# A change to a kernel

A Trainium2 kernel in raw Bass. Each change is traced through the code before it is run; then its result is given, and at the end why.

## The inputs

From the reference program:

~~~python
kernel_name = 'mk_seq_preln_d1_jaxref_r8_3473b1'
~~~

The reference program's inputs, by name, type and shape:

~~~text
L0_attn_tokens: float32 [16, 256, 128]
L0_attn_Wqg: float32 [128, 1280]
L0_attn_Wkv: float32 [128, 1280]
L0_attn_Wout: float32 [1024, 128]
L0_ffn_gate_kernel: float32 [128, 16]
L0_ffn_gate_bias: float32 [16]
L0_ffn_w_gate: float32 [16, 128, 64]
L0_ffn_w_up: float32 [16, 128, 64]
L0_ffn_w_down: float32 [16, 64, 128]
L0_ffn_sw_gate: float32 [128, 128]
L0_ffn_sw_up: float32 [128, 128]
L0_ffn_sw_down: float32 [128, 128]
~~~

## The kernel

This version passes the check below. Parts that the changes do not touch are left out, as marked.

~~~python
from contextlib import ExitStack
import concourse.bass as bass
from concourse import mybir
F32 = mybir.dt.float32
F32R = mybir.dt.float32r
I32 = mybir.dt.int32
ALU = mybir.AluOpType
ACT = mybir.ActivationFunctionType
AX = mybir.AxisListType
P = 128
EPS_LN = 1e-5
INV_EPS = 1e12
MIN_NORM2 = 1e-24
RSQRT_MAGIC = 1597463007.0
SCALE = 2.5
SENTINEL = -2.0e38
def kernel_body(nc, tokens, Wqg, Wkv, Wout, gate_kernel, gate_bias,
                               w_gate, w_up, w_down, sw_gate, sw_up, sw_down, out):
    B, N, D = tokens.shape
    E, _, M = w_gate.shape
    T = N // P
    DV = 64
    H = Wout.shape[0] // DV
    DK = Wqg.shape[1] // H - DV
    NP = H // 2
    EC = E // 2
    FC = EC + 1
    NG = 4
    EG = E // NG
    TOP_K = 4
    HK = H * DK
    HV = H * DV
    SLOTS = NP
    assert D == P and T == 2 and DK == 16 and 2 * M == P and 2 * DV == P and H == E == 16 and FC == 9
    SKIP = ("-", "skip", 0)
    FILL = [
# ... lines 37 to 46 left out
    ENDS = {
# ... lines 48 to 59 left out
    def fill(s):
        return ENDS.get(s, FILL)
    def order(s):
        return [job for slot in fill(s) for job in slot]
    assert all(len(plan) == SLOTS and sum(len(slot) for slot in plan) % 4 == 0 for plan in (FILL, *ENDS.values()))
    OFFSET = {"L": 2, "P": 1, "N": 1, "A": 0, "O": -1, "F": -2, "D": -3}
    JOBS = {"xT": 1, "qk": 2, "v": 4, "g": 4, "ones": 1, "nT": 1, "rT": 1, "rB": 4, "y": 2,
            "x2T": 1, "lg": 1, "gu": FC, "cT": 1, "cB": 4, "y2": 2}
    def stages(s):
        on = {k for k, d in OFFSET.items() if k != "N" and 0 <= s + d < B}
        return on | {"N"} if on & {"P", "O"} else on
    FIRST_STEP, LAST_STEP = -2, B + 2
    with ExitStack() as ctx:
        def sb(name, shape, dt=F32):
            return ctx.enter_context(nc.sbuf_tensor(name, shape, dt))
        def sem(name):
            return ctx.enter_context(nc.semaphore(name))
        wqk = [sb(f"wqk_{k}", [P, 2 * HK], F32R) for k in ("hi", "lo")]
        wv = [sb(f"wv_{k}", [P, HV], F32R) for k in ("hi", "lo")]
        wg = [sb(f"wg_{k}", [P, HV], F32R) for k in ("hi", "lo")]
        weg = [sb(f"weg_{k}", [P, FC * P], F32R) for k in ("hi", "lo")]
        weu = [sb(f"weu_{k}", [P, FC * P], F32R) for k in ("hi", "lo")]
# ... lines 82 to 84 left out
        bias = sb("bias", [P, E])
# ... lines 86 to 90 left out
        lower = sb("lower", [P, NG, NG])
        RAW = 2 * (HK + HV) + 2 * FC * P
        big = sb("big", [P, max(RAW, 3 * NP * N)])
        a2 = big[:, 0:NP * N].rearrange("p (c n) -> p c n", n=N)
        aw = [big[:, q * NP * N:(q + 1) * NP * N].rearrange("p (c n) -> p c n", n=N) for q in (1, 2)]
        raw_experts = 3 * NP * N - 2 * FC * P
        assert 2 * (HK + HV) <= raw_experts and 2 * NP * N - N <= raw_experts
        x_in = [sb(f"x_in{q}", [P, T, D]) for q in range(2)]
        x_res = [sb(f"x_res{q}", [P, T, D]) for q in range(2)]
        xn = sb("xn", [P, T, D])
# ... lines 101 to 104 left out
        qk_rows = [nc.dram_tensor(f"qk_rows{q}", [2 * 2 * NP * 2 * DK, N], F32, kind="Internal").ap() for q in range(2)]
        v = [sb(f"v{m}", [P, T, HV]) for m in range(3)]
        wt = [sb(f"wt{q}", [P, NP, N]) for q in range(2)]
        r = [sb(f"r{k}", [P, 2 * N]) for k in range(2)]
        p = [sb(f"p{k}", [P, 2 * N]) for k in range(4)]
        rs = sb("rs", [P, T, 2, H])
# ... lines 111 to 113 left out
        x1 = [sb(f"x1_{q}", [P, T, D]) for q in range(2)]
        n2row = sb("n2row", [P, N])
        xn2 = sb("xn2", [P, T, D])
        x2t = xn2[:].rearrange("p t d -> p (t d)")
        x2h, x2l = sb("x2h", [P, N], F32R), sb("x2l", [P, N], F32R)
        it = sb("it", [P, FC, N])
        cs = sb("cs", [P, T, 2, E])
        o_sb = sb("o_sb", [P, T, D])
        def norm_tiles(name, n):
            return {k: sb(f"{name}_{k}", [P, n]) for k in ("m", "y", "t")}
        st1, mv1 = sb("st1", [P, T, 6]), sb("mv1", [P, T, 2])
        st2, mv2 = sb("st2", [P, T, 6]), sb("mv2", [P, T, 2])
        minus_half = sb("minus_half", [P, 1])
        var1, rstd1 = sb("var1", [P, T]), sb("rstd1", [P, T])
        var2, rstd2 = sb("var2", [P, T]), sb("rstd2", [P, T])
        NS = T * H
        nt = norm_tiles("norms", NS + T * H)
        ss = nt["m"]
        ssv = ss[:, 0:NS].rearrange("p (t h) -> p t h", t=T)
        rnv = nt["y"][:, 0:NS].rearrange("p (t h) -> p t h", t=T)
        ssqk = sb("ssqk", [P, T, 2 * H])
        n2, rn2 = ss[:, NS:], nt["y"][:, NS:]
        rk2, vs = sb("rk2", [P, T, H]), sb("vs", [P, T, H])
        rq2 = [sb(f"rq2_{q}", [P, T, H]) for q in range(2)]
        nn, bound = sb("nn", [P, T * H]), sb("bound", [P, T * H])
        th, sc = sb("th", [P, T * E]), sb("sc", [P, T * E])
        pairs, gsum = sb("pairs", [P, T * NG, 6]), sb("gsum", [P, T * NG])
        gt, eq = sb("gt", [P, T, NG, NG]), sb("eq", [P, T, NG, NG])
        rank = sb("rank", [P, T * NG])
        EB = E + 8
        cand, repl = sb("cand", [P, T, EB]), sb("repl", [P, T, EB])
        top = sb("top", [P, T, 8])
        chosen = sb("chosen", [P, T, E])
        den, comb = sb("den", [P, T]), sb("comb", [P, T, E])
        split_hi = sb("split_hi", [P, T, H], F32R)
        carrier, carrier2 = sb("carrier", [P, 1]), sb("carrier2", [1, 1])
        ps_s = [ctx.enter_context(nc.psum_tensor(f"ps_s{k}", [P, 512], F32)) for k in range(2)]
        ps_a = [ctx.enter_context(nc.psum_tensor(f"ps_a{k}", [P, 512], F32)) for k in range(2)]
        ps_f = [ctx.enter_context(nc.psum_tensor(f"ps_f{k}", [P, 512], F32)) for k in range(4)]
        bank = {}
        def place_banks(s):
            bank.clear()
            bank.update({job[1:]: ps_f[n % 4] for n, job in enumerate(order(s)) if job != SKIP})
# ... lines 157 to 161 left out
        w_hi, w_lo = sem("w_hi"), sem("w_lo")
        done = {k: sem(f"{k}_done") for k in JOBS}
        read = {k: sem(f"{k}_read") for k in JOBS}
        scores_done, values_done = sem("scores_done"), sem("values_done")
        relu_done, probs_done = sem("relu_done"), sem("probs_done")
        a2_done, aw_done = sem("a2_done"), sem("aw_done")
        ln1_ready, xh_ready, rstd1_ready, rstd2_ready = sem("ln1_ready"), sem("xh_ready"), sem("rstd1_ready"), sem("rstd2_ready")
# ... lines 169 to 172 left out
        n_ready, tanh_n, r_ready = sem("n_ready"), sem("tanh_n"), sem("r_ready")
        ln2_ready, x2h_ready = sem("ln2_ready"), sem("x2h_ready")
        silu_done, c_ready = sem("silu_done"), sem("c_ready")
        ch_l, ch_p, ch_o, ch_n, ch_f = (sem(f"ch_{k}") for k in "lponf")
        ch_norms = sem("ch_norms")
        block = ctx.enter_context(nc.Block())
        def run_flat(step):
            for s in range(FIRST_STEP, LAST_STEP + 1):
                place_banks(s)
                step(s, s % 2, stages(s), s)
        def wait(eng, semaphore, value):
            if not isinstance(value, int) or value > 0:
                eng.wait_ge(semaphore, value)
        def broadcast(ap, shape, at):
            return ap.unsqueeze(at).broadcast_to(shape)
        QK_LOADS = 12 * 16
        def squares_at(j):
            return sq[:, (j % 2) * 512:(j % 2 + 1) * 512]
        @block.sync
        def _(sp):
            def load_x(b, q):
                sp.dma_start(x_in[q][:], tokens[b].rearrange("(t p) d -> p t d", p=P)).then_inc(x_loaded[q], 16)
            load_x(0, 0)
            sp.dma_start(big[:, 0:HK + HV], Wqg).then_inc(w_loaded[0], 16)
# ... lines 197 to 210 left out
            def store_qk(b, q):
                wait(sp, qk_loaded[q], (b - q) * (QK_LOADS // 2))
                rows = qk_rows[q].rearrange("(l p) n -> p l n", p=P)
                sp.dma_start(rows, qk_parts[:].rearrange("p l a c n -> p (l a c) n").bitcast(F32))\
                  .then_inc(qk_stored[q], 16)
# ... lines 216 to 228 left out
            def step(s, q, on, at):
                if "D" in on:
                    sp.wait_ge(read["y2"], (s - 2) * 2)
                    sp.dma_start(out[s - 3].rearrange("(t p) d -> p t d", p=P), o_sb[:])\
                      .then_inc(out_stored, 16)
                if "A" in on:
                    wait(sp, read["y"], 2 * (s - 1))
                    sp.dma_start(x_res[q][:], tokens[s].rearrange("(t p) d -> p t d", p=P)).then_inc(x_back[q], 16)
                if "L" in on:
                    b = s + 2
                    if b + 2 < B:
                        sp.wait_ge(ln1_ready, b + 1)
                        load_x(b + 2, q)
                    sp.wait_ge(read["qk"], 2 * b + 2)
                    store_qk(b, q)
                    sp.wait_ge(qk_stored[q], (b - q) * 8 + 16)
                    wait(sp, scores_done, 16 * (b - 1))
                    load_qk(q)
# ... lines 247 to 252 left out
            def built(ins):
                n[0] += 1
                ins.then_inc(consts_pool, 1)
                pool.wait_ge(consts_pool, n[0])
# ... lines 257 to 278 left out
            def root(dst, src, ready):
                pool.tensor_tensor(dst[:], src[:], minus_half[:].broadcast_to([P, T]), ALU.pow).then_inc(ready, 1)
            def step(s, q, on, at):
                for k in range(SLOTS):
                    if "A" in on:
                        for h in (2 * k, 2 * k + 1):
                            wait(pool, values_done, 8 * s + (h - 4) // 2 + 1)
                            pool.wait_ge(relu_done, 16 * s + h + 1)
                            pool.tensor_tensor(p[h % 4][:], r[h % 2][:], r[h % 2][:], ALU.mult).then_inc(probs_done, 1)
                    if k == 1 and "L" in on:
                        pool.wait_ge(ch_l, 3 * (s + 3))
                        root(rstd1, var1, rstd1_ready)
                    if k == 1 and at == FIRST_STEP:
                        tables()
                    if k == 6 and "O" in on:
                        pool.wait_ge(ch_n, 3 * s)
                        root(rstd2, var2, rstd2_ready)
                    if "P" in on:
                        b = s + 1
                        if k in (4, 5, 6, 7):
                            t, half = divmod(k - 4, 2)
                            pool.wait_ge(vs_ready, b + 1)
                            pool.wait_ge(read["v"], 4 * b + k - 3)
                            view = v[b % 3][:, t, half * 512:(half + 1) * 512].rearrange("p (h d) -> p h d", d=DV)
                            scale = vs[:, t, half * NP:(half + 1) * NP]
                            pool.tensor_tensor(view, view, broadcast(scale, [P, NP, DV], 2), ALU.mult)\
                                .then_inc(v_normed, 1)
            run_flat(step)
        @block.tensor
        def _(pe):
            pe.wait_ge(consts_pool, 3)
            weights = {"qk": 2, "v": 3, "g": 4, "gu": 6, "lg": 7, "y": 7, "y2": 7}
            def three(dst, stat, mov):
                pe.matmul(dst, stat[0], mov[0], start=True, stop=False)
                pe.matmul(dst, stat[0], mov[1], start=False, stop=False)
                return pe.matmul(dst, stat[1], mov[0], start=False, stop=True)
# ... lines 315 to 409 left out
            def scores(b, q, k):
                if k == 0:
                    pe.wait_ge(qk_loaded[q], (b - q) * (QK_LOADS // 2) + QK_LOADS)
                for t in range(T):
                    for e in range(2):
                        if t == 0:
                            wait(pe, relu_done, 16 * b + 2 * k + e - 1)
                        rows = slice(64 * e, 64 * e + 64)
                        last = pe.matmul(ps_s[e][:, t * N:(t + 1) * N],
                                         qkt[q][rows, 1, k, t * P:(t + 1) * P], qkt[q][rows, 0, k, :],
                                         start=True, stop=True)
                        if t == T - 1:
                            last.then_inc(scores_done, 1)
            def step(s, q, on, at):
                if at == FIRST_STEP + 1:
                    pe.wait_ge(consts_pool, 12)
                    pe.wait_ge(consts_dve, 3)
                n = 0
                for k in range(SLOTS):
                    for stage, kind, j in fill(at)[k]:
                        if stage in on:
                            wait_for_bank(n, s, at)
                            filler(stage, kind, j, s, q, on, at)
                        n += 1
                    if k < SLOTS - 1:
                        if "A" in on:
                            scores(s, q, k + 1)
                    elif "A" in stages(at + 1):
                        scores(s + 1, 1 - q, 0)
                    if "A" in on:
                        wait(pe, aw_done, 8 * s + k - 1)
                        if k == 0:
                            pe.wait_ge(v_normed, 4 * s + 4)
                        for t in range(T):
                            for e in range(2):
                                h = 2 * k + e
                                if t == 0:
                                    pe.wait_ge(probs_done, 16 * s + h + 1)
                                last = pe.matmul(ps_a[k % 2][64 * e:64 * e + 64, 0:N],
                                                 v[s % 3][:, t, h * DV:(h + 1) * DV], p[h % 4][:, t * N:(t + 1) * N],
                                                 start=(t == 0), stop=(t == T - 1))
                        last.then_inc(values_done, 1)
            run_flat(step)
        @block.scalar
        def _(act):
# ... lines 455 to 460 left out
            def heads(w, c):
                return w.rearrange("p (h c) -> p h c", c=c)
# ... lines 463 to 465 left out
            def value_weights():
                act.activation(heads(wv[0][:], DV), kv[:, :, DK:], ACT.Copy).then_inc(w_hi, 1)
                act.activation(heads(wg[0][:], DV), gq[:, :, DK:], ACT.Copy).then_inc(w_hi, 1)
                act.wait_ge(consts_dve, 3)
            def expert_weights():
                act.wait_ge(w_loaded[1], 32)
                act.activation(weg[0][:], big[:, base:base + FC * P], ACT.Copy).then_inc(w_hi, 1)
                act.wait_ge(w_loaded[2], 32)
                act.activation(weu[0][:], big[:, base + FC * P:base + 2 * FC * P], ACT.Copy).then_inc(w_hi, 1)
            def gates(j, s, q):
                b = s + 1
                dst = wt[1 - q][:, 2 * j:2 * j + 2, :]
                act.wait_ge(read["g"], 4 * b + j + 1)
                act.activation(dst, dst, ACT.Tanh).then_inc(gate_ready, 1)
            def evacuate(stage, kind, j, s, q):
# ... lines 481 to 495 left out
                elif kind == "v":
                    if j == 0:
                        wait(act, values_done, 8 * (b - 2))
                    act.wait_ge(done[kind], count)
                    act.activation(v[b % 3][:, j // 2, (j % 2) * 512:(j % 2 + 1) * 512], ps[:], ACT.Copy)
                    wait(act, sums_done, 4 * b + j - 1)
                    act.activation(squares_at(j), ps[:], ACT.Square).then_inc(read[kind], 1)
                elif kind == "g":
                    if j == 0:
                        wait(act, aw_done, 8 * (b - 1))
                    act.wait_ge(done[kind], count)
                    dst = wt[pq][:, 2 * j:2 * j + 2, :]
                    act.activation(dst, ps[:].rearrange("p (c n) -> p c n", n=N), ACT.Silu).then_inc(read[kind], 1)
                elif kind == "ones":
                    act.wait_ge(done[kind], count)
                    act.activation(n2row[:], ps[:, 0:N], ACT.Copy).then_inc(read[kind], 1)
                elif kind in ("rT", "cT"):
                    spread, uses = (rt, "rB") if kind == "rT" else (ct, "cB")
                    wait(act, done[uses], 4 * b)
                    act.wait_ge(done[kind], count)
                    act.activation(spread[0:2 * H, :], ps[0:2 * H, 0:N], ACT.Copy).then_inc(read[kind], 1)
                elif kind == "x2T":
                    wait(act, done["gu"], FC * b)
                    act.wait_ge(done[kind], count)
                    act.activation(x2t, ps[:, 0:N], ACT.Copy)
                    act.activation(x2h[:], ps[:, 0:N], ACT.Copy).then_inc(x2h_ready, 1)
                elif kind == "lg":
                    act.wait_ge(done[kind], count)
                    act.activation(th[:], ps[:, 0:T * E], ACT.Tanh, scale=0.5).then_inc(read[kind], 1)
                elif kind == "gu":
                    if j == 0:
                        wait(act, done["y2"], 2 * b)
                    act.wait_ge(done[kind], count)
                    act.activation(it[:, j, :], ps[:, 0:N], ACT.Silu).then_inc(silu_done, 1)
            def step(s, q, on, at):
                for k in range(SLOTS):
                    if "A" in on:
                        for h in (2 * k, 2 * k + 1):
                            wait(act, probs_done, 16 * s + h - 1)
                            act.wait_ge(scores_done, 16 * s + h + 1)
                            act.activation(r[h % 2][:], ps_s[h % 2][:], ACT.Relu).then_inc(relu_done, 1)
                    if ("A" in on and k > 0) or ("O" in on and k == 0):
                        pair, b = (k - 1, s) if k > 0 else (NP - 1, s - 1)
                        if pair == 0:
                            wait(act, done["ones"], s + 2)
                            if at == 0:
                                act.wait_ge(w_lo, 4)
                        act.wait_ge(values_done, 8 * b + pair + 1)
                        act.activation(a2[:, pair, :], ps_a[pair % 2][:, 0:N], ACT.Square).then_inc(a2_done, 1)
                    if at == -1 and k == 4:
                        expert_weights()
                    for stage, kind, j in fill(at)[k]:
                        if stage in on:
                            evacuate(stage, kind, j, s, q)
                        if (kind, j) == ("qk", 1) and at == FIRST_STEP:
                            value_weights()
                        if (kind, j) == ("gu", 0 if at == B else 4) and "O" in on:
                            act.wait_ge(n_ready, s)
                            act.activation(nn[:], nn[:], ACT.Tanh).then_inc(tanh_n, 1)
                    for stage, kind, j in fill(at)[k - 1] if k > 0 else ():
                        if kind == "g" and stage in on:
                            gates(j, s, q)
            run_flat(step)
        @block.vector
        def _(dve):
            class Chain:
                def __init__(self, semaphore, per, b):
                    self.semaphore, self.per, self.b, self.n = semaphore, per, b, 0
                def __call__(self, ins, apart=False):
                    self.n += 1
                    assert self.n <= self.per
                    ins.then_inc(self.semaphore, 1)
                    dve.wait_ge(self.semaphore, self.b * self.per + self.n)
                    if apart:
                        dve.memset(carrier[:], 0.0)
                def end(self):
                    assert self.n == self.per, self.n
            def seed(link, tiles):
                m, y = tiles["m"][:], tiles["y"][:]
                link(dve.tensor_single_scalar(y.bitcast(I32), m.bitcast(I32), 1, ALU.logical_shift_right))
                link(dve.tensor_scalar(y.bitcast(I32), y.bitcast(I32), -1.0, RSQRT_MAGIC, ALU.mult, ALU.add))
            def newton(link, tiles):
                m, y, t = tiles["m"][:], tiles["y"][:], tiles["t"][:]
                link(dve.tensor_tensor(t, m, y, ALU.mult))
                link(dve.scalar_tensor_tensor(out=t, in0=t, scalar=-0.5, in1=y, op0=ALU.mult, op1=ALU.mult))
                link(dve.scalar_tensor_tensor(out=y, in0=t, scalar=1.5, in1=y, op0=ALU.add, op1=ALU.mult))
            NORM_OPS, P_OPS, O_OPS, F_OPS = 11, 2, 4, 17
            def row_stats(link, x, st, mv, var):
                for t in range(T):
                    last = dve.bn_stats(st[:, t, :], x[:, t, :])
                link(last, apart=True)
                for t in range(T):
                    last = dve.bn_aggr(mv[:, t, :], st[:, t, :])
                link(last)
                link(dve.tensor_scalar(var[:], mv[:, :, 1], EPS_LN, None, ALU.add))
            def normed_rows(x, mv, rstd, dst, ready):
                for t in range(T):
                    last = dve.tensor_scalar(dst[:, t, :], x[:, t, :], mv[:, t, 0:1],
                                             rstd[:, t:t + 1], ALU.subtract, ALU.mult)
                last.then_inc(ready, 1)
            n = [0]
            def built(ins):
                n[0] += 1
                ins.then_inc(consts_dve, 1)
                dve.wait_ge(consts_dve, n[0])
# ... lines 601 to 615 left out
            def rest(k, w, raw, c):
                dve.wait_ge(w_hi, k)
                lo, hi = w[1], w[0]
                if c:
                    lo, hi = lo.rearrange("p (h c) -> p h c", c=c), hi.rearrange("p (h c) -> p h c", c=c)
                dve.tensor_tensor(lo, raw, hi.bitcast(F32), ALU.subtract).then_inc(w_lo, 1)
            def query_key_weights():
                rest(1, [w[:, 0:HK] for w in wqk], gq[:, :, 0:DK], DK)
                rest(2, [w[:, HK:2 * HK] for w in wqk], kv[:, :, 0:DK], DK)
            def value_weights():
                rest(3, [w[:] for w in wv], kv[:, :, DK:], DV)
                rest(4, [w[:] for w in wg], gq[:, :, DK:], DV)
                dve.wait_ge(w_lo, 4)
                dve.wait_ge(consts_pool, 12)
                built(dve.tensor_copy(sel[:], selraw))
            def expert_weights():
                rest(5, [w[:] for w in weg], big[:, base:base + FC * P], 0)
                rest(6, [w[:] for w in weu], big[:, base + FC * P:base + 2 * FC * P], 0)
                dve.wait_ge(c_loaded, 80)
                dve.tensor_scalar(bias[:], bias[:], 0.5, None, ALU.add).then_inc(w_lo, 1)
            def low_parts(j, b):
                dve.wait_ge(qk_squared, 2 * b + j + 1)
                dve.tensor_tensor(qk_parts[:, 1, j, :, :], bank[("qk", j)][:].rearrange("p (c n) -> p c n", n=N),
                                  qk_parts[:, 0, j, :, :].bitcast(F32), ALU.subtract).then_inc(read["qk"], 1)
            def sums(j, b):
                t, half = divmod(j, 2)
                dve.wait_ge(read["v"], 4 * b + j + 1)
                dve.tensor_reduce(ssv[:, t, half * NP:(half + 1) * NP],
                                  squares_at(j).rearrange("p (h d) -> p h d", d=DV), AX.X, ALU.add)\
                   .then_inc(sums_done, 1)
            def head_sums(P_on, O_on, s):
                dve.wait_ge(done["nT"], s + 2)
                sums = bank[("nT", 0)][:, 0:T * 3 * H].rearrange("p (t h) -> p t h", t=T)
                if O_on:
                    last = dve.tensor_copy(n2.rearrange("p (t h) -> p t h", t=T), sums[:, :, 0:H])
                if P_on:
                    last = dve.tensor_scalar(ssqk[:], sums[:, :, H:3 * H], MIN_NORM2, None, ALU.max)
                last.then_inc(read["nT"], 1)
            def norms_start(link, P_on, O_on, s):
                if P_on:
                    dve.wait_ge(sums_done, 4 * s + 8)
                dve.wait_ge(read["nT"], s + 2)
                seed(link, nt)
            def head_norms(link, b, c):
                c = c[:].rearrange("p t h -> p (t h)")
                link(dve.tensor_tensor(nn[:], n2, rn2, ALU.mult))
                dve.tensor_tensor(nn[:], nn[:], c, ALU.mult).then_inc(n_ready, 1)
                link(dve.scalar_tensor_tensor(out=bound[:], in0=c, scalar=INV_EPS, in1=rn2, op0=ALU.mult, op1=ALU.min))
                dve.wait_ge(n_ready, b + 1)
            def value_scales(link, b, c):
                link(dve.tensor_scalar(rnv, rnv, INV_EPS, None, ALU.min))
                dve.reciprocal(c[:], ssqk[:, :, 0:H])
                link(dve.reciprocal(rk2[:], ssqk[:, :, H:2 * H]))
                wait(dve, v_normed, 4 * b)
                dve.tensor_tensor(vs[:], rnv, rk2[:], ALU.mult).then_inc(vs_ready, 1)
            def head_scales(link, b):
                dve.wait_ge(tanh_n, b + 1)
                link(dve.tensor_tensor(nn[:], nn[:], bound[:], ALU.mult))
                split(link, rs, nn[:].rearrange("p (t h) -> p t h", t=T), r_ready)
            def split(link, dst, src, ready):
                link(dve.tensor_copy(split_hi[:], src))
                dve.tensor_copy(dst[:, :, 0, :], split_hi[:].bitcast(F32))
                dve.tensor_tensor(dst[:, :, 1, :], src, split_hi[:].bitcast(F32), ALU.subtract).then_inc(ready, 1)
            def route_scores(link, b):
                dve.wait_ge(read["lg"], b + 1)
                link(dve.scalar_tensor_tensor(out=sc[:].rearrange("p (t e) -> p t e", t=T),
                                              in0=th[:].rearrange("p (t e) -> p t e", t=T), scalar=0.5,
                                              in1=broadcast(bias[:], [P, T, E], 1), op0=ALU.mult, op1=ALU.add))
                s4 = sc[:].rearrange("p (g e) -> p g e", e=EG)
                dve.tensor_tensor(pairs[:, :, 0:3], s4[:, :, 0:3], s4[:, :, 1:4], ALU.add)
                dve.tensor_tensor(pairs[:, :, 3:5], s4[:, :, 0:2], s4[:, :, 2:4], ALU.add)
                link(dve.tensor_tensor(pairs[:, :, 5:6], s4[:, :, 0:1], s4[:, :, 3:4], ALU.add))
                link(dve.tensor_reduce(gsum[:], pairs[:], AX.X, ALU.max))
            def route_groups(link):
                s4 = sc[:].rearrange("p (g e) -> p g e", e=EG)
                gs = gsum[:].rearrange("p (t g) -> p t g", t=T)
                other, own = broadcast(gs, [P, T, NG, NG], 2), broadcast(gs, [P, T, NG, NG], 3)
                dve.tensor_tensor(gt[:], other, own, ALU.is_gt)
                link(dve.tensor_tensor(eq[:], other, own, ALU.is_equal))
                link(dve.tensor_tensor(eq[:], eq[:], broadcast(lower[:], [P, T, NG, NG], 1), ALU.mult))
                link(dve.tensor_tensor(gt[:], gt[:], eq[:], ALU.add))
                link(dve.tensor_reduce(rank[:].rearrange("p (t g) -> p t g", t=T), gt[:], AX.X, ALU.add))
                for t in range(T):
                    out = cand[:, t, 0:E].rearrange("p (g e) -> p g e", e=EG)
                    kept = broadcast(rank[:, t * NG:(t + 1) * NG], [P, NG, EG], 2)
                    last = dve.scalar_tensor_tensor(out=out, in0=kept, scalar=2.0, in1=s4[:, t * NG:(t + 1) * NG, :],
                                                    op0=ALU.is_lt, op1=ALU.mult)
                link(last)
            def route_experts(link, b):
# ... lines 705 to 710 left out
                    last = dve.match_replace(repl[:, t, :], top[:, t, :], cand[:, t, :], 0.0)
                link(last)
                link(dve.tensor_tensor(chosen[:], cand[:, :, 0:E], repl[:, :, 0:E], ALU.subtract))
                link(dve.tensor_reduce(den[:], chosen[:], AX.X, ALU.add))
                link(dve.tensor_scalar(den[:], den[:], 1e-20, None, ALU.add))
                link(dve.reciprocal(den[:], den[:]))
                link(dve.scalar_tensor_tensor(out=comb[:], in0=chosen[:], scalar=SCALE,
                                              in1=broadcast(den[:], [P, T, E], 2), op0=ALU.mult, op1=ALU.mult))
                split(link, cs, comb[:], c_ready)
            def step(s, q, on, at):
                pq = 1 - q
                O, F = "O" in on, "F" in on
# ... lines 723 to 725 left out
                if F:
                    link_f = Chain(ch_f, F_OPS, fb)
                def gate_up(cs):
                    for c in cs:
                        dve.wait_ge(silu_done, FC * fb + c + 1)
                        dve.tensor_tensor(it[:, c, :], bank[("gu", c)][:, N:2 * N], it[:, c, :], ALU.mult)\
                           .then_inc(read["gu"], 1)
                def scale_heads(js):
                    for j in js:
                        dve.wait_ge(done["rB"], 4 * b + j + 1)
                        dve.wait_ge(aw_done, 8 * b + 8)
                        part = aw[pq][:, 2 * j:2 * j + 2, :]
                        dve.tensor_tensor(part, bank[("rB", j)][:].rearrange("p (c n) -> p c n", n=N), part, ALU.mult)\
                           .then_inc(read["rB"], 1)
                def scale_hidden(js):
                    for j in js:
                        dve.wait_ge(read["gu"], FC * fb + 2 * j + 2)
                        dve.wait_ge(done["cB"], 4 * fb + j + 1)
                        part = it[:, 2 * j:2 * j + 2, :]
                        dve.tensor_tensor(part, bank[("cB", j)][:].rearrange("p (c n) -> p c n", n=N), part,
                                          ALU.mult).then_inc(read["cB"], 1)
                def output_rows(ts=(0, 1)):
                    db = s - 3
                    wait(dve, out_stored, 16 * db)
                    for t in ts:
                        dve.wait_ge(done["y2"], 2 * db + t + 1)
                        dve.tensor_tensor(o_sb[:, t, :], bank[("y2", t)][:, 0:D], x1[pq][:, t, :], ALU.add)\
                           .then_inc(read["y2"], 1)
# ... lines 754 to 762 left out
                def gated_heads(k):
                    if ("A" in on and k > 0) or (O and k == 0):
                        pair, ab, ap = (k - 1, s, q) if k > 0 else (NP - 1, b, pq)
                        dve.wait_ge(a2_done, 8 * ab + pair + 1)
                        dve.wait_ge(gate_ready, 4 * ab + pair // 2 + 1)
                        if pair == 0:
                            wait(dve, done["y"], 2 * (s - 1))
                        dve.tensor_tensor(aw[ap][:, pair, :], ps_a[pair % 2][:, 0:N], wt[ap][:, pair, :], ALU.mult)\
                           .then_inc(aw_done, 1)
                def head_norm_roots():
                    norms_start(link_norms, P_on, O, s)
                    for _ in range(3):
                        newton(link_norms, nt)
                def residual_row(t):
                    dve.wait_ge(done["y"], 2 * b + t + 1)
                    dve.tensor_tensor(x1[pq][:, t, :], bank[("y", t)][:, 0:D], x_res[pq][:, t, :], ALU.add)\
                       .then_inc(read["y"], 1)
                def second_norm():
                    wait(dve, done["lg"], b)
                    dve.wait_ge(rstd2_ready, b + 1)
                    normed_rows(x1[pq], mv2, rstd2, xn2, ln2_ready)
                def low_rows():
                    dve.wait_ge(x2h_ready, b + 1)
                    dve.tensor_tensor(x2l[:], bank[("x2T", 0)][:, 0:N], x2h[:].bitcast(F32), ALU.subtract)\
                       .then_inc(read["x2T"], 1)
# ... lines 788 to 839 left out
                for k in range(SLOTS):
# ... lines 841 to 873 left out
                    if k == 3:
# ... lines 875 to 883 left out
                        if L_on:
                            wait(dve, done["xT"], s + 2)
                            dve.wait_ge(rstd1_ready, s + 3)
                            normed_rows(x_in[q], mv1, rstd1, xn, ln1_ready)
                        if at == FIRST_STEP:
                            query_key_weights()
                        if F:
# ... lines 891 to 907 left out
                    if k == 5:
                        gated_heads(k)
                        if at == -1:
                            expert_weights()
                            dve.wait_ge(w_lo, 7)
                        if O:
                            dve.wait_ge(x_back[pq], (b - pq) * 8 + 16)
# ... lines 915 to 951 left out
_INS = ["L0_attn_tokens", "L0_attn_Wqg", "L0_attn_Wkv", "L0_attn_Wout", "L0_ffn_gate_kernel", "L0_ffn_gate_bias",
        "L0_ffn_w_gate", "L0_ffn_w_up", "L0_ffn_w_down", "L0_ffn_sw_gate", "L0_ffn_sw_up", "L0_ffn_sw_down"]
def kernel(**inputs):
# ... lines 955 to 959 left out
    for name in _INS:
        a = np.ascontiguousarray(inputs[name])
        arrays[f"in_{name}"] = a
        args.append(nc.dram_tensor(f"in_{name}", a.shape, mybir.dt.from_np(a.dtype), kind="ExternalInput").ap())
    shape = inputs["L0_attn_tokens"].shape
    args.append(nc.dram_tensor("out_0", shape, F32, kind="ExternalOutput").ap())
# ... lines 966 to 969 left out
~~~

## The check

Each version is built for the chip and then run in the instruction-level simulator with its race detector on. The run must end, and the outputs must be finite and agree with the reference within bounds. A version can fail by a data race, a semaphore race, a deadlock, NaN or inf, wrong values, a read of memory that it has not written, or a refusal by the build. The simulator fills memory that was never written with NaN and refuses most reads of bytes that still belong to an earlier tile. The race detector takes semaphore waits and drains, with what follows from them, as order. Queue order serves between TensorE's matmuls and transposes, except in the row-tile case below; on another engine it does not order a compute instruction's write after an earlier compute instruction's read, whatever the distance. It also counts as data races, when nothing orders them, two engines on one PSUM bank and 32-partition quadrant, reads included; two matmuls from different row tiles of one tiling mode into one bank and quadrant; and two Pool instructions in which different Q7 cores both read or both write the same 16 partitions, the cores being counted from each operand's start partition. A wait on an engine's compute instruction covers its earlier compute instructions. Most reads of SBUF or PSUM bytes last written under another tensor's name are refused, padding included.

## Change 1, to the kernel above

~~~diff
--- before.py
+++ after.py
@@ -1,3 +1,4 @@
+import math
 from contextlib import ExitStack
 import concourse.bass as bass
 from concourse import mybir
@@ -119,37 +120,44 @@
         it = sb("it", [P, FC, N])
         cs = sb("cs", [P, T, 2, E])
         o_sb = sb("o_sb", [P, T, D])
-        def norm_tiles(name, n):
-            return {k: sb(f"{name}_{k}", [P, n]) for k in ("m", "y", "t")}
         st1, mv1 = sb("st1", [P, T, 6]), sb("mv1", [P, T, 2])
         st2, mv2 = sb("st2", [P, T, 6]), sb("mv2", [P, T, 2])
         minus_half = sb("minus_half", [P, 1])
         var1, rstd1 = sb("var1", [P, T]), sb("rstd1", [P, T])
         var2, rstd2 = sb("var2", [P, T]), sb("rstd2", [P, T])
         NS = T * H
-        nt = norm_tiles("norms", NS + T * H)
-        ss = nt["m"]
+        ss, half_m = sb("norms_m", [P, NS + T * H]), sb("norms_t", [P, NS + T * H])
         ssv = ss[:, 0:NS].rearrange("p (t h) -> p t h", t=T)
-        rnv = nt["y"][:, 0:NS].rearrange("p (t h) -> p t h", t=T)
         ssqk = sb("ssqk", [P, T, 2 * H])
-        n2, rn2 = ss[:, NS:], nt["y"][:, NS:]
+        n2 = ss[:, NS:]
         rk2, vs = sb("rk2", [P, T, H]), sb("vs", [P, T, H])
         rq2 = [sb(f"rq2_{q}", [P, T, H]) for q in range(2)]
-        nn, bound = sb("nn", [P, T * H]), sb("bound", [P, T * H])
-        th, sc = sb("th", [P, T * E]), sb("sc", [P, T * E])
-        pairs, gsum = sb("pairs", [P, T * NG, 6]), sb("gsum", [P, T * NG])
-        gt, eq = sb("gt", [P, T, NG, NG]), sb("eq", [P, T, NG, NG])
+        bound, pairs = sb("bound", [P, T * H]), sb("pairs", [P, T * NG, 6])
+        sc, gsum, gt = sb("sc", [P, T * E]), sb("gsum", [P, T * NG]), sb("gt", [P, T, NG, NG])
         rank = sb("rank", [P, T * NG])
         EB = E + 8
-        cand, repl = sb("cand", [P, T, EB]), sb("repl", [P, T, EB])
+        cand = sb("cand", [P, T, EB])
         top = sb("top", [P, T, 8])
         chosen = sb("chosen", [P, T, E])
-        den, comb = sb("den", [P, T]), sb("comb", [P, T, E])
-        split_hi = sb("split_hi", [P, T, H], F32R)
         carrier, carrier2 = sb("carrier", [P, 1]), sb("carrier2", [1, 1])
         ps_s = [ctx.enter_context(nc.psum_tensor(f"ps_s{k}", [P, 512], F32)) for k in range(2)]
         ps_a = [ctx.enter_context(nc.psum_tensor(f"ps_a{k}", [P, 512], F32)) for k in range(2)]
         ps_f = [ctx.enter_context(nc.psum_tensor(f"ps_f{k}", [P, 512], F32)) for k in range(4)]
+        def scratch(k, at, shape):
+            n = math.prod(shape)
+            flat = ps_a[k][:, N + at:N + at + n]
+            if len(shape) == 1:
+                return flat
+            names = "abc"[:len(shape)]
+            return flat.rearrange(f"p ({' '.join(names)}) -> p {' '.join(names)}", **dict(zip(names[1:], shape[1:])))
+        roots, nn = scratch(0, 0, [NS + T * H]), scratch(0, 64, [T * H])
+        rnv, rn2 = roots[:, 0:NS].rearrange("p (t h) -> p t h", t=T), roots[:, NS:]
+        rstd_seen = {1: scratch(0, 96, [T]), 2: scratch(0, 98, [T])}
+        th, sc_too = scratch(1, 0, [T * E]), scratch(1, 32, [T * E])
+        gsum_too = scratch(1, 64, [T * NG])
+        eq = scratch(1, 104, [T, NG, NG])
+        den, comb = scratch(1, 136, [T]), scratch(1, 144, [T, E])
+        repl = scratch(1, 176, [T, EB])
         bank = {}
         def place_banks(s):
             bank.clear()
@@ -175,6 +183,7 @@
         silu_done, c_ready = sem("silu_done"), sem("c_ready")
         ch_l, ch_p, ch_o, ch_n, ch_f = (sem(f"ch_{k}") for k in "lponf")
         ch_norms = sem("ch_norms")
+        rstd_copied = sem("rstd_copied")
         block = ctx.enter_context(nc.Block())
         def run_flat(step):
             for s in range(FIRST_STEP, LAST_STEP + 1):
@@ -521,7 +530,7 @@
                     act.activation(x2h[:], ps[:, 0:N], ACT.Copy).then_inc(x2h_ready, 1)
                 elif kind == "lg":
                     act.wait_ge(done[kind], count)
-                    act.activation(th[:], ps[:, 0:T * E], ACT.Tanh, scale=0.5).then_inc(read[kind], 1)
+                    act.activation(th, ps[:, 0:T * E], ACT.Tanh, scale=0.5).then_inc(read[kind], 1)
                 elif kind == "gu":
                     if j == 0:
                         wait(act, done["y2"], 2 * b)
@@ -551,7 +560,7 @@
                             value_weights()
                         if (kind, j) == ("gu", 0 if at == B else 4) and "O" in on:
                             act.wait_ge(n_ready, s)
-                            act.activation(nn[:], nn[:], ACT.Tanh).then_inc(tanh_n, 1)
+                            act.activation(nn, nn, ACT.Tanh).then_inc(tanh_n, 1)
                     for stage, kind, j in fill(at)[k - 1] if k > 0 else ():
                         if kind == "g" and stage in on:
                             gates(j, s, q)
@@ -570,12 +579,12 @@
                         dve.memset(carrier[:], 0.0)
                 def end(self):
                     assert self.n == self.per, self.n
-            def seed(link, tiles):
-                m, y = tiles["m"][:], tiles["y"][:]
+            def seed(link):
+                m, y = ss[:], roots
                 link(dve.tensor_single_scalar(y.bitcast(I32), m.bitcast(I32), 1, ALU.logical_shift_right))
                 link(dve.tensor_scalar(y.bitcast(I32), y.bitcast(I32), -1.0, RSQRT_MAGIC, ALU.mult, ALU.add))
-            def newton(link, tiles):
-                m, y, t = tiles["m"][:], tiles["y"][:], tiles["t"][:]
+            def newton(link):
+                m, y, t = ss[:], roots, half_m[:]
                 link(dve.tensor_tensor(t, m, y, ALU.mult))
                 link(dve.scalar_tensor_tensor(out=t, in0=t, scalar=-0.5, in1=y, op0=ALU.mult, op1=ALU.mult))
                 link(dve.scalar_tensor_tensor(out=y, in0=t, scalar=1.5, in1=y, op0=ALU.add, op1=ALU.mult))
@@ -588,10 +597,16 @@
                     last = dve.bn_aggr(mv[:, t, :], st[:, t, :])
                 link(last)
                 link(dve.tensor_scalar(var[:], mv[:, :, 1], EPS_LN, None, ALU.add))
-            def normed_rows(x, mv, rstd, dst, ready):
+            copies = [0]
+            def normed_rows(which, x, mv, rstd, dst, ready):
+                seen = rstd_seen[which]
+                copies[0] += 1
+                dve.tensor_copy(seen, rstd[:]).then_inc(rstd_copied, 1)
+                dve.wait_ge(rstd_copied, copies[0])
                 for t in range(T):
-                    last = dve.tensor_scalar(dst[:, t, :], x[:, t, :], mv[:, t, 0:1],
-                                             rstd[:, t:t + 1], ALU.subtract, ALU.mult)
+                    last = dve.scalar_tensor_tensor(out=dst[:, t, :], in0=x[:, t, :], scalar=mv[:, t, 0:1],
+                                                    in1=seen[:, t:t + 1].broadcast_to([P, D]),
+                                                    op0=ALU.subtract, op1=ALU.mult)
                 last.then_inc(ready, 1)
             n = [0]
             def built(ins):
@@ -655,11 +670,11 @@
                 if P_on:
                     dve.wait_ge(sums_done, 4 * s + 8)
                 dve.wait_ge(read["nT"], s + 2)
-                seed(link, nt)
+                seed(link)
             def head_norms(link, b, c):
                 c = c[:].rearrange("p t h -> p (t h)")
-                link(dve.tensor_tensor(nn[:], n2, rn2, ALU.mult))
-                dve.tensor_tensor(nn[:], nn[:], c, ALU.mult).then_inc(n_ready, 1)
+                link(dve.tensor_tensor(nn, n2, rn2, ALU.mult))
+                dve.tensor_tensor(nn, nn, c, ALU.mult).then_inc(n_ready, 1)
                 link(dve.scalar_tensor_tensor(out=bound[:], in0=c, scalar=INV_EPS, in1=rn2, op0=ALU.mult, op1=ALU.min))
                 dve.wait_ge(n_ready, b + 1)
             def value_scales(link, b, c):
@@ -670,30 +685,34 @@
                 dve.tensor_tensor(vs[:], rnv, rk2[:], ALU.mult).then_inc(vs_ready, 1)
             def head_scales(link, b):
                 dve.wait_ge(tanh_n, b + 1)
-                link(dve.tensor_tensor(nn[:], nn[:], bound[:], ALU.mult))
-                split(link, rs, nn[:].rearrange("p (t h) -> p t h", t=T), r_ready)
+                link(dve.tensor_tensor(nn, nn, bound[:], ALU.mult))
+                split(link, rs, nn.rearrange("p (t h) -> p t h", t=T), r_ready)
             def split(link, dst, src, ready):
-                link(dve.tensor_copy(split_hi[:], src))
-                dve.tensor_copy(dst[:, :, 0, :], split_hi[:].bitcast(F32))
-                dve.tensor_tensor(dst[:, :, 1, :], src, split_hi[:].bitcast(F32), ALU.subtract).then_inc(ready, 1)
+                hi = dst[:, :, 0, :]
+                link(dve.tensor_copy(hi.bitcast(F32R), src))
+                dve.tensor_tensor(dst[:, :, 1, :], src, hi, ALU.subtract).then_inc(ready, 1)
             def route_scores(link, b):
                 dve.wait_ge(read["lg"], b + 1)
-                link(dve.scalar_tensor_tensor(out=sc[:].rearrange("p (t e) -> p t e", t=T),
-                                              in0=th[:].rearrange("p (t e) -> p t e", t=T), scalar=0.5,
-                                              in1=broadcast(bias[:], [P, T, E], 1), op0=ALU.mult, op1=ALU.add))
+                for dst in (sc_too, sc[:]):
+                    last = dve.scalar_tensor_tensor(out=dst.rearrange("p (t e) -> p t e", t=T),
+                                                    in0=th.rearrange("p (t e) -> p t e", t=T), scalar=0.5,
+                                                    in1=broadcast(bias[:], [P, T, E], 1), op0=ALU.mult, op1=ALU.add)
+                link(last)
+                too = sc_too.rearrange("p (g e) -> p g e", e=EG)
                 s4 = sc[:].rearrange("p (g e) -> p g e", e=EG)
-                dve.tensor_tensor(pairs[:, :, 0:3], s4[:, :, 0:3], s4[:, :, 1:4], ALU.add)
-                dve.tensor_tensor(pairs[:, :, 3:5], s4[:, :, 0:2], s4[:, :, 2:4], ALU.add)
-                link(dve.tensor_tensor(pairs[:, :, 5:6], s4[:, :, 0:1], s4[:, :, 3:4], ALU.add))
+                dve.tensor_tensor(pairs[:, :, 0:3], s4[:, :, 0:3], too[:, :, 1:4], ALU.add)
+                dve.tensor_tensor(pairs[:, :, 3:5], s4[:, :, 0:2], too[:, :, 2:4], ALU.add)
+                link(dve.tensor_tensor(pairs[:, :, 5:6], s4[:, :, 0:1], too[:, :, 3:4], ALU.add))
+                dve.tensor_reduce(gsum_too, pairs[:], AX.X, ALU.max)
                 link(dve.tensor_reduce(gsum[:], pairs[:], AX.X, ALU.max))
             def route_groups(link):
-                s4 = sc[:].rearrange("p (g e) -> p g e", e=EG)
-                gs = gsum[:].rearrange("p (t g) -> p t g", t=T)
-                other, own = broadcast(gs, [P, T, NG, NG], 2), broadcast(gs, [P, T, NG, NG], 3)
+                s4 = sc_too.rearrange("p (g e) -> p g e", e=EG)
+                other = broadcast(gsum[:].rearrange("p (t g) -> p t g", t=T), [P, T, NG, NG], 2)
+                own = broadcast(gsum_too.rearrange("p (t g) -> p t g", t=T), [P, T, NG, NG], 3)
                 dve.tensor_tensor(gt[:], other, own, ALU.is_gt)
-                link(dve.tensor_tensor(eq[:], other, own, ALU.is_equal))
-                link(dve.tensor_tensor(eq[:], eq[:], broadcast(lower[:], [P, T, NG, NG], 1), ALU.mult))
-                link(dve.tensor_tensor(gt[:], gt[:], eq[:], ALU.add))
+                link(dve.tensor_tensor(eq, other, own, ALU.is_equal))
+                link(dve.tensor_tensor(eq, eq, broadcast(lower[:], [P, T, NG, NG], 1), ALU.mult))
+                link(dve.tensor_tensor(gt[:], gt[:], eq, ALU.add))
                 link(dve.tensor_reduce(rank[:].rearrange("p (t g) -> p t g", t=T), gt[:], AX.X, ALU.add))
                 for t in range(T):
                     out = cand[:, t, 0:E].rearrange("p (g e) -> p g e", e=EG)
@@ -711,12 +730,12 @@
                     last = dve.match_replace(repl[:, t, :], top[:, t, :], cand[:, t, :], 0.0)
                 link(last)
                 link(dve.tensor_tensor(chosen[:], cand[:, :, 0:E], repl[:, :, 0:E], ALU.subtract))
-                link(dve.tensor_reduce(den[:], chosen[:], AX.X, ALU.add))
-                link(dve.tensor_scalar(den[:], den[:], 1e-20, None, ALU.add))
-                link(dve.reciprocal(den[:], den[:]))
-                link(dve.scalar_tensor_tensor(out=comb[:], in0=chosen[:], scalar=SCALE,
-                                              in1=broadcast(den[:], [P, T, E], 2), op0=ALU.mult, op1=ALU.mult))
-                split(link, cs, comb[:], c_ready)
+                link(dve.tensor_reduce(den, chosen[:], AX.X, ALU.add))
+                link(dve.tensor_scalar(den, den, 1e-20, None, ALU.add))
+                link(dve.reciprocal(den, den))
+                link(dve.scalar_tensor_tensor(out=comb, in0=chosen[:], scalar=SCALE,
+                                              in1=broadcast(den, [P, T, E], 2), op0=ALU.mult, op1=ALU.mult))
+                split(link, cs, comb, c_ready)
             def step(s, q, on, at):
                 pq = 1 - q
                 O, F = "O" in on, "F" in on
@@ -772,7 +791,7 @@
                 def head_norm_roots():
                     norms_start(link_norms, P_on, O, s)
                     for _ in range(3):
-                        newton(link_norms, nt)
+                        newton(link_norms)
                 def residual_row(t):
                     dve.wait_ge(done["y"], 2 * b + t + 1)
                     dve.tensor_tensor(x1[pq][:, t, :], bank[("y", t)][:, 0:D], x_res[pq][:, t, :], ALU.add)\
@@ -780,7 +799,7 @@
                 def second_norm():
                     wait(dve, done["lg"], b)
                     dve.wait_ge(rstd2_ready, b + 1)
-                    normed_rows(x1[pq], mv2, rstd2, xn2, ln2_ready)
+                    normed_rows(2, x1[pq], mv2, rstd2, xn2, ln2_ready)
                 def low_rows():
                     dve.wait_ge(x2h_ready, b + 1)
                     dve.tensor_tensor(x2l[:], bank[("x2T", 0)][:, 0:N], x2h[:].bitcast(F32), ALU.subtract)\
@@ -884,7 +903,7 @@
                         if L_on:
                             wait(dve, done["xT"], s + 2)
                             dve.wait_ge(rstd1_ready, s + 3)
-                            normed_rows(x_in[q], mv1, rstd1, xn, ln1_ready)
+                            normed_rows(1, x_in[q], mv1, rstd1, xn, ln1_ready)
                         if at == FIRST_STEP:
                             query_key_weights()
                         if F:
~~~

### Trace

1. Hunks in order.
 - `import math`: used by `scratch` only.
 - Allocation: `norm_tiles` goes; `ss` and `half_m` stay in SBUF. `roots`, `nn`, `rnv`, `rn2`, `rstd_seen` move to `ps_a[0]` from column N. `th`, `sc_too`, `gsum_too`, `eq`, `den`, `comb`, `repl` move to `ps_a[1]` from column N. `split_hi` is dropped.
 - Semaphore `rstd_copied` is added.
 - Scalar queue: `th` and `nn` Tanh now write PSUM.
 - `seed`/`newton`: y is `roots` in PSUM.
 - `normed_rows`: copies rstd into `seen`, then uses `scalar_tensor_tensor`.
 - `head_norms`, `head_scales`, `split`, `route_*`: same operations with one operand in PSUM; `split` rounds directly into `dst[:, :, 0, :]`.
 - Call sites pass the new arguments.

2. Sizes. N = T·P = 256. Bank 0: `roots` 64 columns at 256..319, `nn` 320..351, seen 352..355. Bank 1: `th` 256..287, `sc_too` 288..319, `gsum_too` 320..327, `eq` 360..391, `den` 392..393, `comb` 400..431, `repl` 432..479 (2·24 = 48). All lie below 512 and are disjoint, and the values matmuls use columns 0:256. No bytes overlap, and SBUF shrinks.

3. Operand legality. A VectorE instruction may take at most one tensor input from PSUM. `tensor_tensor(t, m, y)`: m is SBUF, y PSUM. `nn*bound`: one PSUM input. `eq*lower`: one. `is_gt(other, own)`: `gsum` SBUF, `gsum_too` PSUM. `pairs`: `sc` and `too`, one each. `cand`: `rank` SBUF, `sc_too` PSUM. `comb`: `chosen` SBUF, `den` PSUM. The last subtraction of `split`: `src` PSUM, `hi` SBUF. All PSUM writes are 4-byte. Nothing on Pool touches the moved names in the printed lines; `root` still writes `rstd1` in SBUF. That explains the copy into `seen`. No refusal is visible.

4. First reads. `seed` writes `roots` before `newton` reads it. `th` is written by the Tanh and read after `dve.wait_ge(read["lg"], b + 1)`. `gsum_too` precedes the linked `gsum` reduction, whose wait covers it. `seen` is waited for: copies[0] goes 1, 2, 3 and `rstd_copied` follows, incremented only by this queue. `split`: the link covers the rounded copy before the subtraction. These values are correctly ordered among themselves.

5. Does anything order the new scratch accesses against the other users of the banks? The values matmuls write `ps_a[k % 2][64 * e:64 * e + 64, 0:N]`, covering all four quadrants over e = 0, 1. The scratch uses all 128 partitions. Different columns do not help: the Trainium skill's PSUM page states that two engines on one bank and quadrant collide even at disjoint columns, and that guarding must go by bank × quadrant.

6. The existing handshake, run in slot k of a middle step s. PE before values k: `wait(pe, aw_done, 8 * s + k - 1)`, which needs pair k−2 consumed by VectorE. ScalarE's Square of pair k−1 waits `values_done`; VectorE's `gated_heads(k)` waits `a2_done` for pair k−1. With k = 3: once `gated_heads(3)` has consumed pair 2 (bank 0), `aw_done` reaches 8s+3 and values 4 may start in bank 0. Values 3 in bank 1 needed only 8s+2, so it may already run. Thus after any `gated_heads(k)` this handshake lets PE into bank k % 2 for pair k and into the other for pair k+1. The other gate, `probs_done`, follows relu and Pool, not the scratch work.

7. Apply this to bank 0. `head_norm_roots` issues two seed operations and nine Newton operations on `roots`, each with a semaphore wait, so the chain is long. No line of `seed` or `newton` waits for `values_done`, and no PE line before the values matmuls waits for `ch_norms`. In steady steps A, P and O are on together, so values matmuls run beside it. `normed_rows(1, ...)` in slot 3 also works in bank 0: its added copy writes the bank and its two tensor operations read it. If it runs after `gated_heads(3)`, the `aw_done` handshake admits values 4; if before, values 2 may be unfinished. A filler wait could hold PE in some slot; `wait_for_bank` and the fill table are left out, but neither line added here makes such a wait.

8. Bank 1. `route_scores`, `route_groups` and `route_experts` make a 17-link chain on `ch_f`, touching `th`, `sc_too`, `eq`, `repl`, `den`, `comb`. Each odd pair of the A stage writes that bank from PE, ScalarE Squares it, then VectorE reads it. None of the new operations waits on `values_done` or `a2_done`. A long chain next to an odd pair of the A stage would need a chance ordering.

9. ScalarE's new writes. The `th` Tanh waits `done["lg"]`. If it sits in odd slot k, values k needs only relus issued earlier in that slot, so PE may write bank 1 beside it. If k is even, values k−1 is finished and values k+1 needs later relus, which closes the PE side. Then `gated_heads(k)` reads `ps_a[1]` after only `a2_done`, which was incremented before the Tanh, so VectorE and ScalarE meet there unless the lg work itself depends on that read. The Tanh on `nn` waits `n_ready`, and has the same exposure in bank 0.

10. Other outcomes. Does `start=True` in a values matmul damage the scratch? It clears bits over the bank, not data, so values stay intact in a serial run. Could `rstd_copied` deadlock? Its increment precedes its own wait. No numeric loss appears: reciprocal-root steps are unchanged in FP32.

11. Weighing. The arithmetic, operand rules, column layout and local RAW waits hold. The fault is that SBUF scratch became PSUM scratch in two banks PE, ScalarE and VectorE already share, while only a self-wait was added. Hidden filler waits might order some pairs, but hardly all the chains against eight pairs per step. The forecast is a bank-conflict data race, first in the steps where A overlaps the norm, routing or layer-norm chains.

Verdict before the run: it fails with a data race (chance of passing: 5 in 100).

### Result

The version failed with a data race.

~~~text
PsumBankConflict: PSUM bank conflict (core 0): PE WRITE(ps_a0) and the earlier DVE WRITE(ps_a0) both use PSUM bank 2, partitions 0-31, and nothing orders them: the earlier instruction is DVE instruction #85 and engine PE is only synchronized with DVE instructions through #76.
Prior Instruction I-9482 : DVE TensorScalarPtr wait:S[ch_norms]>=18 out=[dt.float32@ps_a0_set+256:[[512, 128], [1, 64]]] in=[dt.float32@norms_t_set:[[64, 128], [1, 64]], 1.5, dt.float32@ps_a0_set+256:[[512, 128], [1, 64]]] op0=AluOpType.add reverse0=False op1=AluOpType.mult reverse1=False apply_transpose=False is_tensor_scalar_addr=False is_scalar_tensor_tensor=True is_tensor_tensor_scan=False negate_second_output=False  update:S[ch_norms]++1
Current Instruction I-1671 :  PE Matmult wait:S[probs_done]>=5 out=[dt.float32@ps_a0_set:[[512, 64], [1, 256]]] in=[dt.float32@p0_set:[[512, 128], [1, 256]], dt.float32@v0_set+256:[[2048, 128], [1, 64]]] start_tensor_calc=True stop_tensor_calc=False tile_size=(128, 64) tile_position=(0, 0) 
~~~

## Trying a fix

Steps 5 to 7 name the fault. `probs_done>=5` is `16 * s + h + 1` with s = 0, h = 4, so pair 2. `ch_norms>=18` precedes link 19 = 11 + 8, the second Newton round's `roots` write. The repair tried here gives the scratch a bank without PE; for step 9's Tanhs it keeps ScalarE out too.

~~~diff
--- before.py
+++ after.py
@@ -133,5 +133,6 @@
         rk2, vs = sb("rk2", [P, T, H]), sb("vs", [P, T, H])
         rq2 = [sb(f"rq2_{q}", [P, T, H]) for q in range(2)]
-        bound, pairs = sb("bound", [P, T * H]), sb("pairs", [P, T * NG, 6])
+        th, nn = sb("th", [P, T * E])[:], sb("nn", [P, T * H])[:]
+        pairs = sb("pairs", [P, T * NG, 6])
         sc, gsum, gt = sb("sc", [P, T * E]), sb("gsum", [P, T * NG]), sb("gt", [P, T, NG, NG])
         rank = sb("rank", [P, T * NG])
@@ -142,21 +143,23 @@
         carrier, carrier2 = sb("carrier", [P, 1]), sb("carrier2", [1, 1])
         ps_s = [ctx.enter_context(nc.psum_tensor(f"ps_s{k}", [P, 512], F32)) for k in range(2)]
-        ps_a = [ctx.enter_context(nc.psum_tensor(f"ps_a{k}", [P, 512], F32)) for k in range(2)]
+        ps_a = [ctx.enter_context(nc.psum_tensor("ps_a0", [P, 512], F32))] * 2
+        ps_w = ctx.enter_context(nc.psum_tensor("ps_w", [P, 512], F32))
         ps_f = [ctx.enter_context(nc.psum_tensor(f"ps_f{k}", [P, 512], F32)) for k in range(4)]
-        def scratch(k, at, shape):
+        def scratch(at, shape):
             n = math.prod(shape)
-            flat = ps_a[k][:, N + at:N + at + n]
+            flat = ps_w[:, at:at + n]
             if len(shape) == 1:
                 return flat
             names = "abc"[:len(shape)]
             return flat.rearrange(f"p ({' '.join(names)}) -> p {' '.join(names)}", **dict(zip(names[1:], shape[1:])))
-        roots, nn = scratch(0, 0, [NS + T * H]), scratch(0, 64, [T * H])
+        roots = scratch(0, [NS + T * H])
+        product, bound = scratch(64, [T * H]), scratch(96, [T * H])
         rnv, rn2 = roots[:, 0:NS].rearrange("p (t h) -> p t h", t=T), roots[:, NS:]
-        rstd_seen = {1: scratch(0, 96, [T]), 2: scratch(0, 98, [T])}
-        th, sc_too = scratch(1, 0, [T * E]), scratch(1, 32, [T * E])
-        gsum_too = scratch(1, 64, [T * NG])
-        eq = scratch(1, 104, [T, NG, NG])
-        den, comb = scratch(1, 136, [T]), scratch(1, 144, [T, E])
-        repl = scratch(1, 176, [T, EB])
+        rstd_seen = {1: scratch(128, [T]), 2: scratch(130, [T])}
+        bias_half, sc_too = scratch(136, [E]), scratch(160, [T * E])
+        gsum_too = scratch(192, [T * NG])
+        eq = scratch(200, [T, NG, NG])
+        den, comb = scratch(232, [T]), scratch(240, [T, E])
+        repl = scratch(272, [T, EB])
         bank = {}
         def place_banks(s):
@@ -447,5 +450,5 @@
                         scores(s + 1, 1 - q, 0)
                     if "A" in on:
-                        wait(pe, aw_done, 8 * s + k - 1)
+                        wait(pe, aw_done, 8 * s + k)
                         if k == 0:
                             pe.wait_ge(v_normed, 4 * s + 4)
@@ -648,5 +651,5 @@
                 rest(6, [w[:] for w in weu], big[:, base + FC * P:base + 2 * FC * P], 0)
                 dve.wait_ge(c_loaded, 80)
-                dve.tensor_scalar(bias[:], bias[:], 0.5, None, ALU.add).then_inc(w_lo, 1)
+                dve.tensor_scalar(bias_half, bias[:], 0.5, None, ALU.add).then_inc(w_lo, 1)
             def low_parts(j, b):
                 dve.wait_ge(qk_squared, 2 * b + j + 1)
@@ -674,7 +677,7 @@
             def head_norms(link, b, c):
                 c = c[:].rearrange("p t h -> p (t h)")
-                link(dve.tensor_tensor(nn, n2, rn2, ALU.mult))
-                dve.tensor_tensor(nn, nn, c, ALU.mult).then_inc(n_ready, 1)
-                link(dve.scalar_tensor_tensor(out=bound[:], in0=c, scalar=INV_EPS, in1=rn2, op0=ALU.mult, op1=ALU.min))
+                link(dve.tensor_tensor(product, n2, rn2, ALU.mult))
+                dve.tensor_tensor(nn, product, c, ALU.mult).then_inc(n_ready, 1)
+                link(dve.scalar_tensor_tensor(out=bound, in0=c, scalar=INV_EPS, in1=rn2, op0=ALU.mult, op1=ALU.min))
                 dve.wait_ge(n_ready, b + 1)
             def value_scales(link, b, c):
@@ -686,6 +689,6 @@
             def head_scales(link, b):
                 dve.wait_ge(tanh_n, b + 1)
-                link(dve.tensor_tensor(nn, nn, bound[:], ALU.mult))
-                split(link, rs, nn.rearrange("p (t h) -> p t h", t=T), r_ready)
+                link(dve.tensor_tensor(product, nn, bound, ALU.mult))
+                split(link, rs, product.rearrange("p (t h) -> p t h", t=T), r_ready)
             def split(link, dst, src, ready):
                 hi = dst[:, :, 0, :]
@@ -697,5 +700,5 @@
                     last = dve.scalar_tensor_tensor(out=dst.rearrange("p (t e) -> p t e", t=T),
                                                     in0=th.rearrange("p (t e) -> p t e", t=T), scalar=0.5,
-                                                    in1=broadcast(bias[:], [P, T, E], 1), op0=ALU.mult, op1=ALU.add)
+                                                    in1=broadcast(bias_half, [P, T, E], 1), op0=ALU.mult, op1=ALU.add)
                 link(last)
                 too = sc_too.rearrange("p (g e) -> p g e", e=EG)
~~~

`ps_w` is touched by VectorE alone and ends at column 319. `ps_a` is one bank, serialized as values, Square, gated product, next values; the total stays eight banks. Every repaired VectorE operation keeps at most one PSUM input. The main risk is deadlock: values k now waits for `gated_heads(k)`, and left-out VectorE lines before it might wait for a PE filler of slot k + 1. A left-out use of `bias` is a smaller risk. Passing looks somewhat more likely than not. Chance of passing: 69 in 100.

The patched version passed the check.

The run confirms that the reported conflict is gone and that the stricter `aw_done` wait neither deadlocks nor hits a refusal; the patched version was not run on a chip. The patch cures the fault. It gives up the overlap of values k with the Square and gated product of pair k - 1, and `th` and `nn` return to SBUF. No run tested the `th`, `nn` and bias hunks alone, so their need is not proven.

## Why change 1 failed

The deciding rule is the one that the Trainium skill's PSUM page and the message share: order engines by bank and quadrant, not by columns. Before the change `nt["y"]` was in SBUF, so in the `ps_a` banks `aw_done` had only the values, the Squares and the gated products to order. By the page a chip is harmed when the accesses overlap: `PSUM_COLLISION` even at disjoint columns, with colliding VectorE writes mostly dropped (not run).

The trace in hindsight. The forecast was right. Step 7 decided it, with steps 5 and 6, whose wait arithmetic holds. Step 6 is too broad in "not the scratch work": ScalarE's Tanh on `nn` waits for `n_ready`, so the relus queued behind it, and the `probs_done` counts that follow them, come after part of the scratch work, and values 0 also waits for `v_normed`. None of this ordered the reported pair. Step 9 is false in "after only `a2_done`": `gated_heads` also waits `gate_ready`, though nothing printed ties that to the Tanh. Step 1's "same operations" is false for `route_scores`, which now also computes the scores and the group maxima a second time, into `sc_too` and `gsum_too`. Step 8's 17-link chain rests partly on the left-out `route_experts` and call sites. The result settles that no left-out wait ordered the reported pair; the routing and Tanh conflicts of steps 8 and 9 stay unshown. The patched version has neither: routing scratch lies in `ps_w`, and `th` and `nn` in SBUF.

To carry over. When SBUF scratch moves into spare columns of a PSUM bank that other engines use, check each new access against every engine on that bank and quadrant; a handshake that counts only the old consumer does not cover a new access issued after the counted instruction.
